# Start-up and tail of the pipelined router/projection kernel: which piece takes the pre-turned path, how the first two pairs are transposed, where the condition and expert weights are split, and how the last image is stored

A Trainium2 kernel in raw Bass, reviewed for correctness before it was run.

## The reference

~~~python
import numpy as np
import jax
import jax.numpy as jnp
def _softmax(x, axis=-1):
    return jax.nn.softmax(x, axis=axis)
def _gelu(x):
    return jax.nn.gelu(x, approximate=True)
def _silu(x):
    return jax.nn.silu(x)
def _sigmoid(x):
    return jax.nn.sigmoid(x)
def _layernorm(x, axis=-1, eps=1e-05):
    m = jnp.mean(x, axis=axis, keepdims=True)
    v = jnp.var(x, axis=axis, keepdims=True)
    return (x - m) / jnp.sqrt(v + eps)
def _scatter_add(tgt, idx, src, axis=0):
    return tgt.at[idx].add(src)
def _segment_sum(src, seg, n):
    return jax.ops.segment_sum(src, seg, n)
kernel_name = 'mk_adaln_ffn_d1_seqx_r2_8be9c0'
def setup_inputs(seed: int=0):
    np.random.seed(seed)
    _w = jnp.asarray
    def _rec_inputs():
        import jax
        import jax.numpy as jnp
        _rk = jax.random.key(seed)
        x = -7.109e-05 + 0.9999 * jax.random.normal(jax.random.fold_in(_rk, 1), (64, 128, 2048), jnp.float32)
        _lenS = 128 - jax.random.randint(jax.random.fold_in(_rk, 7), (64,), 0, max(1, 128 // 4) + 1, jnp.int32)
        _lenS2 = 128 - jax.random.randint(jax.random.fold_in(_rk, 8), (64,), 0, max(1, 128 // 4) + 1, jnp.int32)
        itok_B_0_15 = jax.random.randint(jax.random.fold_in(_rk, 11), (64,), 0, 16, jnp.int32)
        return (x, itok_B_0_15)
    x, itok_B_0_15 = _rec_inputs()
    def _L0_cond_setup():
        import jax, jax.numpy as jnp
        import numpy as np
        B, C, T = (64, 128, 2048)
        S, D = (16, 128)
        key = jax.random.key(seed)
        k1, k2, k3 = jax.random.split(key, 3)
        x = jax.random.normal(k1, (B, C, T), dtype=jnp.float32)
        condition = jax.random.randint(k2, (B,), 0, S, dtype=jnp.int64)
        bound = float(np.sqrt(6.0 / C))
        weights = jax.random.uniform(k3, (S, C, D), dtype=jnp.float32, minval=-bound, maxval=bound)
        return {'x': x, 'condition': condition, 'weights': weights}
    _L0_cond_all = _L0_cond_setup()
    _L0_cond_in = {k: v for k, v in _L0_cond_all.items() if k in ('weights',)}
    del _L0_cond_all
    def _L0_ffn_setup():
        import jax, jax.numpy as jnp
        import numpy as np
        K_TOP = 8
        key = jax.random.key(seed)
        k1, k2, k3 = jax.random.split(key, 3)
        B, S, H, E = (4, 2048, 2048, 64)
        hidden_states = jax.random.normal(k1, (B, S, H), dtype=jnp.float32)
        router_weight = jax.random.normal(k2, (E, H), dtype=jnp.float32)
        router_bias = jnp.zeros((E,), dtype=jnp.float32)
        expert_bias = jax.random.normal(k3, (E, H), dtype=jnp.float32) * 0.1
        return {'hidden_states': hidden_states, 'router_weight': router_weight, 'router_bias': router_bias, 'expert_bias': expert_bias}
    _L0_ffn_all = _L0_ffn_setup()
    _L0_ffn_in = {k: v for k, v in _L0_ffn_all.items() if k in ('router_weight', 'router_bias', 'expert_bias')}
    del _L0_ffn_all
    return {'x': x, 'itok_B_0_15': itok_B_0_15, 'L0_cond_weights': _L0_cond_in['weights'], 'L0_ffn_router_weight': _L0_ffn_in['router_weight'], 'L0_ffn_router_bias': _L0_ffn_in['router_bias'], 'L0_ffn_expert_bias': _L0_ffn_in['expert_bias']}
def reference(x, itok_B_0_15, L0_cond_weights, L0_ffn_router_weight, L0_ffn_router_bias, L0_ffn_expert_bias):
    import jax
    import jax.numpy as jnp
    def _L0_cond_ref(x, condition, weights):
        import jax, jax.numpy as jnp
        import numpy as np
        B, C, T = (64, 128, 2048)
        S, D = (16, 128)
        W = weights[condition]
        return jnp.einsum('bct,bcd->bdt', x, W)
    def _L0_ffn_ref(hidden_states, router_weight, router_bias, expert_bias):
        import jax, jax.numpy as jnp
        import numpy as np
        K_TOP = 8
        B, S, H = hidden_states.shape
        E = router_weight.shape[0]
        T = B * S
        flat = hidden_states.reshape(T, H)
        logits = jnp.einsum('th,eh->te', flat, router_weight) + router_bias
        scores = jax.nn.softmax(logits, axis=-1)
        topk_w, topk_idx = jax.lax.top_k(scores, K_TOP)
        w_sum = topk_w.sum(axis=-1, keepdims=True)
        w_dense = jnp.zeros((T, E), dtype=scores.dtype).at[jnp.arange(T)[:, None], topk_idx].add(topk_w)
        bias_mix = jnp.einsum('te,eh->th', w_dense, expert_bias)
        out = flat * w_sum + bias_mix
        return out.reshape(B, S, H)
    x = x + _L0_ffn_ref(_L0_cond_ref(x, itok_B_0_15, L0_cond_weights), L0_ffn_router_weight, L0_ffn_router_bias, L0_ffn_expert_bias)
    return x
_drawn_inputs = setup_inputs
def setup_inputs(seed=0):
    import zlib
    import numpy as np
    out = dict(_drawn_inputs(seed))
    spreads = {'L0_ffn_router_bias': (0.0, 0.1)}
    factors = {}
    for name, (base, spread) in spreads.items():
        noise = np.random.default_rng([zlib.crc32(name.encode()), seed]).standard_normal(out[name].shape)
        drawn = base * np.exp(spread * noise) if base else spread * noise
        out[name] = jnp.asarray(drawn.astype(out[name].dtype))
    for name, factor in factors.items():
        out[name] = (out[name] * factor).astype(out[name].dtype)
    return out
~~~

## The kernel before

This version passed the check below.

~~~python
from contextlib import ExitStack
import concourse.bass as bass
from concourse import mybir
F32 = mybir.dt.float32
F32R = mybir.dt.float32r
I32 = mybir.dt.int32
ALU = mybir.AluOpType
ACT = mybir.ActivationFunctionType
AX = mybir.AxisListType
P = 128
PIECE = 512
LOWEST = -3.0e38
XRING = 8
UNROLL = 4
TURNED = 1
def adaln_router(nc, x, condition, weights, router_weight, router_bias, expert_bias, out):
    B, C, T = x.shape
    S, _, D = weights.shape
    E = router_weight.shape[0]
    PIECES = T // PIECE
    SLOTS = 2 * PIECES
    BLOCKS = PIECE // P
    TB = T // P
    HALF = T // 2
    PH = PIECES // 2
    PLAIN = PIECES - 1
    RUN = P
    GROUPS = C // 32
    LOOPS = B // 2 // UNROLL - 1
    assert C == P and D == P and E == 64 and B % (2 * UNROLL) == 0 and PIECES == 4
    with ExitStack() as ctx:
        def sb(name, shape, dt=F32):
            return ctx.enter_context(nc.sbuf_tensor(name, shape, dt))
        def bank(name):
            return ctx.enter_context(nc.psum_tensor(name, [P, PIECE], F32))
        def sem(name):
            return ctx.enter_context(nc.semaphore(name))
        ident = sb("ident", [P, P])
        cond_sb = sb("cond_sb", [1, B], I32)
        bias_sb = sb("bias_sb", [P, E])
        router_hl = sb("router_hl", [P, TB, 2, E], F32R)
        expert_hl = sb("expert_hl", [P, T], F32R)
        w_all_hl = sb("w_all_hl", [P, 2, S, D], F32R)
        x_sb = sb("x_sb", [P, XRING, T])
        x_turn = sb("x_turn", [P, 2, 2, GROUPS, RUN])
        x_hi = sb("x_hi", [P, 2, T], F32R)
        x_lo = sb("x_lo", [P, 2, T], F32R)
        out_sb = sb("out_sb", [P, 2, T])
        w_sb = sb("w_sb", [P, 4, D])
        w_hl = sb("w_hl", [P, 8, 2, D], F32R)
        xt_hi = sb("xt_hi", [P, 2, BLOCKS, 2, P], F32R)
        xt_lo = sb("xt_lo", [P, 2, BLOCKS, 2, P], F32R)
        kept_t_hi = sb("kept_t_hi", [P, 2, 2, P], F32R)
        kept_t_lo = sb("kept_t_lo", [P, 2, 2, P], F32R)
        w_sum = sb("w_sum", [P, 2, 2])
        zt_sb = sb("zt_sb", [P, 2, P])
        z_sb = sb("z_sb", [P, 2, E])
        logits = sb("logits", [P, 2, E])
        rest = sb("rest", [P, 2, E])
        top8 = sb("top8", [P, 2, 8])
        neg_max = sb("neg_max", [P, 2])
        e_all = sb("e_all", [P, 2, E])
        e_rest = sb("e_rest", [P, 2, E])
        e_kept = sb("e_kept", [P, 2, E])
        sums = sb("sums", [P, 2, 2])
        inv_sums = sb("inv_sums", [P, 2, 2])
        kept_twice = sb("kept_twice", [P, 2, 2, E])
        w_all = out_sb[:, 0, :].rearrange("p (s d) -> p s d", s=S)
        expert_sb = out_sb[:, 1, :]
        router_sb = x_sb[0:E, XRING - 1, :]
        xt_ps = [bank(f"xt_ps{i}") for i in range(4)]
        p_ps = [bank(f"p_ps{i}") for i in range(2)]
        zt_ps = bank("zt_ps")
        scores_ps = bank("scores_ps")
        z_ps = scores_ps[:, 0:4 * E]
        logits_ps = scores_ps[:, 4 * E:6 * E]
        kept_t_ps = scores_ps[:, 0:2 * P]
        x_loaded = [sem(f"x_loaded{i}") for i in range(XRING)]
        first_half_loaded = [sem(f"first_half_loaded{i}") for i in range(2)]
        x_turn_loaded = [sem(f"x_turn_loaded{i}") for i in range(2)]
        out_stored = [sem(f"out_stored{i}") for i in range(2)]
        router_loaded = sem("router_loaded")
        w_loaded = sem("w_loaded")
        expert_loaded = sem("expert_loaded")
        bias_loaded = sem("bias_loaded")
        cond_loaded = sem("cond_loaded")
        ident_zero = sem("ident_zero")
        ident_ready = sem("ident_ready")
        router_in_ps = sem("router_in_ps")
        router_hi_ready = sem("router_hi_ready")
        router_ready = sem("router_ready")
        expert_hi_ready = sem("expert_hi_ready")
        expert_ready = sem("expert_ready")
        w_all_hi_ready = sem("w_all_hi_ready")
        w_all_ready = sem("w_all_ready")
        x_lo_ready = sem("x_lo_ready")
        xt_in_ps = sem("xt_in_ps")
        relaid_in_ps = sem("relaid_in_ps")
        xt_hi_ready = sem("xt_hi_ready")
        xt_lo_ready = sem("xt_lo_ready")
        p_ready = sem("p_ready")
        finished = sem("finished")
        routed = sem("routed")
        x_hi_ready = sem("x_hi_ready")
        w_hl_ready = sem("w_hl_ready")
        w_ready = sem("w_ready")
        zt_ready = sem("zt_ready")
        z_in_ps = sem("z_in_ps")
        z_ready = sem("z_ready")
        logits_in_ps = sem("logits_in_ps")
        logits_ready = sem("logits_ready")
        top8_ready = sem("top8_ready")
        rest_ready = sem("rest_ready")
        neg_max_ready = sem("neg_max_ready")
        exp_ready = sem("exp_ready")
        e_kept_ready = sem("e_kept_ready")
        inv_ready = sem("inv_ready")
        kept_ready = sem("kept_ready")
        w_sum_ready = sem("w_sum_ready")
        kept_t_in_ps = sem("kept_t_in_ps")
        kept_t_hi_ready = sem("kept_t_hi_ready")
        kept_t_ready = sem("kept_t_ready")
        def is_loop(m):
            return not isinstance(m, int)
        def wait(eng, s, value):
            if is_loop(value) or value > 0:
                eng.wait_ge(s, value)
        def steps(eng, step):
            for j in range(-UNROLL, 0):
                i = UNROLL + j
                step(0, j, True, i >= 1, i >= 2)
            with eng.Fori(0, LOOPS) as m:
                for j in range(UNROLL):
                    step(m, j, True, True, True)
            step(LOOPS, 0, False, True, True)
            step(LOOPS, 1, False, False, True)
        def first(m, o):
            return not is_loop(m) and 4 * m + o == 0
        def loads(m, o, r):
            return 16 * (m + (2 * o + r) // XRING + 1)
        block = ctx.enter_context(nc.Block())
        @block.sync
        def _(sp):
            def load(m, o, r):
                b = 8 * m + 2 * o + r
                wait(sp, finished, PIECES * (b - XRING + 1))
                place = (2 * o + r) % XRING
                sp.dma_start(x_sb[:, place, :], x[b, :, :]).then_inc(x_loaded[place], 16)
            def store(m, o, r):
                b = 8 * m + 2 * o + r
                for h in range(2):
                    sp.wait_ge(finished, PIECES * b + PH * (h + 1))
                    sp.dma_start(out[b, :, h * HALF:(h + 1) * HALF],
                                 out_sb[:, r, h * HALF:(h + 1) * HALF]).then_inc(out_stored[r], 16)
            x_pairs = x.rearrange("(i r) (g c) t -> i c (r g) t", r=2, c=32)
            def load_turned(m, o):
                i = 4 * m + o
                wait(sp, relaid_in_ps, 2 * (i - 1))
                for a in range(GROUPS):
                    t0 = TURNED * PIECE + a * RUN
                    sp.dma_start(x_turn[32 * a:32 * (a + 1), o % 2, :, :, :].rearrange("p r g s -> p (r g) s"),
                                 x_pairs[i, :, :, t0:t0 + RUN]).then_inc(x_turn_loaded[o % 2], 16)
            sp.dma_start(router_sb, router_weight).then_inc(router_loaded, 16)
            for h, landed in ((0, first_half_loaded), (1, x_loaded)):
                for r in range(2):
                    cols = slice(h * HALF, (h + 1) * HALF)
                    sp.dma_start(x_sb[:, r, cols], x[r, :, cols]).then_inc(landed[r], 16)
                if h == 0:
                    load_turned(0, 0)
            sp.dma_start(cond_sb[:, :], condition).then_inc(cond_loaded, 16)
            sp.dma_start(w_all, weights.rearrange("s c d -> c s d")).then_inc(w_loaded, 16)
            load(0, 1, 0)
            load(0, 1, 1)
            load_turned(0, 1)
            sp.dma_start(bias_sb[:, :], router_bias.to_broadcast([P, E])).then_inc(bias_loaded, 16)
            for r in range(2):
                sp.dma_start(expert_sb[r * E:(r + 1) * E, :], expert_bias).then_inc(expert_loaded, 16)
            load(0, 2, 0)
            load(0, 2, 1)
            load_turned(0, 2)
            sp.wait_ge(router_in_ps, 1)
            for r in range(2):
                load(0, 3, r)
                if r == 0:
                    load_turned(0, 3)
                store(0, 0, r)
            with sp.Fori(0, LOOPS) as m:
                for i in range(UNROLL, 2 * UNROLL):
                    for r in range(2):
                        load(m, i, r)
                        if r == 0:
                            load_turned(m, i)
                        store(m, i - 3, r)
            for o in range(1, UNROLL):
                for r in range(2):
                    store(LOOPS, o, r)
            for s in out_stored:
                sp.wait_ge(s, 16 * B)
        @block.tensor
        def _(pe):
            def transposes(m, o, v):
                r, n = v % 2, v // 2
                if n == TURNED:
                    return
                if first(m, o) and n == 0:
                    pe.wait_ge(first_half_loaded[r], 16)
                if n == (PH if first(m, o) else 0):
                    pe.wait_ge(x_loaded[(2 * o + r) % XRING], loads(m, o, r))
                wait(pe, xt_lo_ready, SLOTS * (4 * m + o) + v - 3)
                for q in range(BLOCKS):
                    c0 = n * PIECE + q * P
                    last = pe.transpose(xt_ps[v % 4][:, q * P:(q + 1) * P],
                                        x_sb[:, (2 * o + r) % XRING, c0:c0 + P], ident[:, :])
                last.then_inc(xt_in_ps, 1)
            def route(m, o, n):
                i = 4 * m + o
                if n == 0:
                    wait(pe, zt_ready, i)
                pe.wait_ge(xt_lo_ready, SLOTS * i + 2 * n + 2)
                for q in range(BLOCKS):
                    t = n * BLOCKS + q
                    for xt in (xt_hi, xt_lo):
                        last = pe.matmul(zt_ps[:, 0:2 * P],
                                         router_hl[:, t, :, :].rearrange("p a e -> p (a e)"),
                                         xt[:, n % 2, q, :, :].rearrange("p r c -> p (r c)"),
                                         start=(t == 0 and xt is xt_hi),
                                         stop=(t == TB - 1 and xt is xt_lo))
                last.then_inc(routed, 1)
            def turn_z(m, o):
                i = 4 * m + o
                wait(pe, kept_t_ready, i)
                wait(pe, logits_ready, i)
                pe.wait_ge(zt_ready, i + 1)
                for r in range(2):
                    last = pe.transpose(z_ps[:, r * 2 * E:(r + 1) * 2 * E], zt_sb[:, r, :], ident[:, :])
                last.then_inc(z_in_ps, 1)
            def score(m, o):
                i = 4 * m + o
                pe.wait_ge(w_ready, 2 * i + 2)
                pe.wait_ge(z_ready, i + 1)
                for r in range(2):
                    last = pe.matmul(logits_ps[:, r * E:(r + 1) * E], w_sb[:, (2 * o + r) % 4, :],
                                     z_sb[:, r, :], start=True, stop=True)
                last.then_inc(logits_in_ps, 1)
            def turn_kept(m, o):
                i = 4 * m + o
                pe.wait_ge(kept_ready, 2 * i + 2)
                for r in range(2):
                    last = pe.transpose(kept_t_ps[:, r * P:(r + 1) * P],
                                        kept_twice[:, r, :, :].rearrange("p a e -> p (a e)"), ident[:, :])
                last.then_inc(kept_t_in_ps, 1)
            def project(m, o, v):
                r, n = v // PIECES, v % PIECES
                b = 8 * m + 2 * o + r
                pe.wait_ge(x_lo_ready, PIECES * b + n + 1)
                wait(pe, finished, PIECES * b + n - 1)
                acc = p_ps[n % 2][:, :]
                cols = slice(n * PIECE, (n + 1) * PIECE)
                w = w_hl[:, (2 * o + r) % 8, :, :]
                if n == 0:
                    pe.wait_ge(w_hl_ready, b + 1)
                pe.matmul(acc, w[:, 0, :], x_hi[:, r, cols], start=True, stop=False)
                pe.matmul(acc, w[:, 0, :], x_lo[:, r, cols], start=False, stop=False)
                pe.matmul(acc, w[:, 1, :], x_hi[:, r, cols], start=False, stop=False)
                if v == 0:
                    pe.wait_ge(kept_t_ready, 4 * m + o + 1)
                pe.matmul(acc, kept_t_hi[:, o % 2, r, :], expert_hl[:, cols], start=False, stop=False)
                pe.matmul(acc, kept_t_lo[:, o % 2, r, :], expert_hl[:, cols],
                          start=False, stop=True).then_inc(p_ready, 1)
            pe.wait_ge(ident_ready, 1)
            pe.wait_ge(router_loaded, 16)
            for t in range(TB):
                q = t % (TB // 2)
                if t // BLOCKS == TURNED:
                    block_of_router = router_sb[:, TURNED * PIECE:(TURNED + 1) * PIECE].rearrange(
                        "e (k j) -> e j k", k=P)[:, t % BLOCKS, :]
                else:
                    block_of_router = router_sb[:, t * P:(t + 1) * P]
                last = pe.transpose(p_ps[t // (TB // 2)][:, q * E:(q + 1) * E], block_of_router, ident[0:E, 0:E])
            last.then_inc(router_in_ps, 1)
            def step(m, j, new, mid, old):
                i = UNROLL + j
                for v in range(SLOTS):
                    if new:
                        transposes(m, i, v)
                    if mid and v == 3:
                        score(m, i - 1)
                    if mid and v == 7:
                        turn_kept(m, i - 1)
                    if old:
                        if i == 2 and v == 0:
                            pe.wait_ge(expert_ready, 1)
                        project(m, i - 2, v)
                    if mid and v == 1:
                        turn_z(m, i - 1)
                    if mid and v == 0:
                        route(m, i - 1, PIECES - 1)
                    if new and v in ((2, 4, 6) if old else (3, 5, 7)):
                        if i == 0 and v == 3:
                            pe.wait_ge(router_ready, 2)
                        route(m, i, v // 2 - 1)
            steps(pe, step)
        @block.scalar
        def _(act):
            def xt_high(m, o, v):
                r, n = v % 2, v // 2
                i = 4 * m + o
                if n == TURNED:
                    act.wait_ge(relaid_in_ps, 2 * i + v - 2 * TURNED + 1)
                else:
                    act.wait_ge(xt_in_ps, 2 * PLAIN * i + (v if n < TURNED else v - 2) + 1)
                wait(act, routed, PIECES * i + n - 1)
                act.copy(xt_hi[:, n % 2, :, r, :],
                         xt_ps[v % 4][:, :].rearrange("p (q c) -> p q c", c=P)).then_inc(xt_hi_ready, 1)
            def x_high(m, o, r, h):
                b = 8 * m + 2 * o + r
                act.wait_ge(x_loaded[(2 * o + r) % XRING], loads(m, o, r))
                wait(act, p_ready, PIECES * (b - 1))
                cols = slice(h * HALF, (h + 1) * HALF)
                act.copy(x_hi[:, r, cols], x_sb[:, (2 * o + r) % XRING, cols]).then_inc(x_hi_ready, 1)
            def zt_copy(m, o):
                i = 4 * m + o
                act.wait_ge(routed, PIECES * (i + 1))
                act.copy(zt_sb[:, :, :], zt_ps[:, 0:2 * P].rearrange("p (r c) -> p r c", r=2)).then_inc(zt_ready, 1)
            def exponentials(m, o):
                i = 4 * m + o
                wait(act, inv_ready, i)
                act.wait_ge(neg_max_ready, i + 1)
                for r in range(2):
                    act.activation(e_all[:, r, :], logits[:, r, :], ACT.Exp, bias=neg_max[:, r:r + 1],
                                   accum_out=sums[:, 1, r:r + 1]).then_inc(exp_ready, 1)
                act.wait_ge(rest_ready, 2 * i + 2)
                for r in range(2):
                    act.activation(e_rest[:, r, :], rest[:, r, :], ACT.Exp,
                                   bias=neg_max[:, r:r + 1]).then_inc(exp_ready, 1)
            def kept_high(m, o):
                i = 4 * m + o
                wait(act, p_ready, SLOTS * (i - 1))
                act.wait_ge(kept_t_in_ps, i + 1)
                act.copy(kept_t_hi[:, o % 2, :, :],
                         kept_t_ps.rearrange("p (r c) -> p r c", r=2)).then_inc(kept_t_hi_ready, 1)
            def norm(m, o):
                i = 4 * m + o
                wait(act, kept_t_in_ps, i)
                act.wait_ge(inv_ready, i + 1)
                for r in range(2):
                    act.mul(kept_twice[:, r, :, :], e_kept[:, r, :].unsqueeze(1).to_broadcast([P, 2, E]),
                            inv_sums[:, 0, r:r + 1]).then_inc(kept_ready, 1)
                wait(act, finished, SLOTS * (i - 1))
                for r in range(2):
                    act.mul(w_sum[:, o % 2, r:r + 1], sums[:, 0, r:r + 1],
                            inv_sums[:, 1, r:r + 1]).then_inc(w_sum_ready, 1)
            act.wait_ge(router_in_ps, 1)
            for g in range(2):
                act.copy(router_hl[:, g * TB // 2:(g + 1) * TB // 2, 0, :],
                         p_ps[g][:, :].rearrange("p (t e) -> p t e", e=E)).then_inc(router_hi_ready, 1)
            def step(m, j, new, mid, old):
                i = UNROLL + j
                for v in range(SLOTS):
                    if i == 0 and v == 7:
                        act.wait_ge(w_loaded, 16)
                        act.copy(w_all_hl[:, 0, :, :], w_all).then_inc(w_all_hi_ready, 1)
                    if i == 1 and v == 4:
                        act.wait_ge(expert_loaded, 32)
                        act.copy(expert_hl[:, :], expert_sb).then_inc(expert_hi_ready, 1)
                    if mid and v == 1:
                        zt_copy(m, i - 1)
                    if new:
                        xt_high(m, i, v)
                    if mid and v == 6:
                        norm(m, i - 1)
                    if mid and v == 7:
                        kept_high(m, i - 1)
                    if old and v in (0, 2):
                        x_high(m, i - 2, 1, v // 2)
                    if mid and v in (5, 6):
                        x_high(m, i - 1, 0, v - 5)
                    if mid and v == 4:
                        exponentials(m, i - 1)
            steps(act, step)
        @block.vector
        def _(dve):
            def xt_low(m, o, v):
                r, n = v % 2, v // 2
                dve.wait_ge(xt_hi_ready, SLOTS * (4 * m + o) + v + 1)
                dve.tensor_tensor(xt_lo[:, n % 2, :, r, :], xt_ps[v % 4][:, :].rearrange("p (q c) -> p q c", c=P),
                                  xt_hi[:, n % 2, :, r, :].bitcast(F32), ALU.subtract).then_inc(xt_lo_ready, 1)
            def relay(m, o, v):
                r = v % 2
                i = 4 * m + o
                if v == 2 * TURNED:
                    dve.wait_ge(x_turn_loaded[o % 2], 16 * GROUPS * (2 * m + o // 2 + 1))
                wait(dve, xt_lo_ready, SLOTS * i + v - 3)
                dve.transpose(xt_ps[v % 4][:, :].rearrange("p (q g c) -> p q g c", g=GROUPS, c=32),
                              x_turn[:, o % 2, r, :, :].rearrange("p g (c q) -> p q g c", c=32)
                              ).then_inc(relaid_in_ps, 1)
            def z_sum(m, o):
                dve.wait_ge(z_in_ps, 4 * m + o + 1)
                dve.tensor_reduce(z_sb[:, :, :], z_ps.rearrange("p (r a e) -> p r e a", r=2, a=2),
                                  AX.X, ALU.add).then_inc(z_ready, 1)
            def add_bias(m, o):
                i = 4 * m + o
                dve.wait_ge(logits_in_ps, i + 1)
                wait(dve, exp_ready, 4 * i)
                dve.tensor_tensor(logits[:, :, :], logits_ps.rearrange("p (r e) -> p r e", r=2),
                                  bias_sb[:, :].unsqueeze(1).to_broadcast([P, 2, E]),
                                  ALU.add).then_inc(logits_ready, 1)
            def top(m, o):
                for r in range(2):
                    dve.max(top8[:, r, :], logits[:, r, :]).then_inc(top8_ready, 1)
                dve.wait_ge(top8_ready, 2 * (4 * m + o) + 2)
                dve.tensor_scalar(neg_max[:, :], top8[:, :, 0], -1.0, None,
                                  ALU.mult).then_inc(neg_max_ready, 1)
                for r in range(2):
                    dve.match_replace(rest[:, r, :], top8[:, r, :], logits[:, r, :],
                                      LOWEST).then_inc(rest_ready, 1)
            def keep(m, o):
                i = 4 * m + o
                dve.wait_ge(exp_ready, 4 * i + 4)
                for r in range(2):
                    dve.scalar_tensor_tensor(e_kept[:, r, :], e_all[:, r, :], 1.0, e_rest[:, r, :],
                                             ALU.mult, ALU.subtract,
                                             accum_out=sums[:, 0, r:r + 1]).then_inc(e_kept_ready, 1)
                dve.wait_ge(e_kept_ready, 2 * i + 2)
                dve.reciprocal(inv_sums[:, :, :], sums[:, :, :]).then_inc(inv_ready, 1)
            def kept_low(m, o):
                dve.wait_ge(kept_t_hi_ready, 4 * m + o + 1)
                dve.tensor_tensor(kept_t_lo[:, o % 2, :, :],
                                  kept_t_ps.rearrange("p (r c) -> p r c", r=2),
                                  kept_t_hi[:, o % 2, :, :].bitcast(F32), ALU.subtract).then_inc(kept_t_ready, 1)
            def finish(m, o, v):
                r, n = v // PIECES, v % PIECES
                cols = slice(n * PIECE, (n + 1) * PIECE)
                if v == 0:
                    dve.wait_ge(w_sum_ready, 2 * (4 * m + o) + 2)
                if n == 0:
                    wait(dve, out_stored[r], 32 * (4 * m + o))
                dve.wait_ge(p_ready, SLOTS * (4 * m + o) + v + 1)
                dve.scalar_tensor_tensor(out_sb[:, r, cols], p_ps[n % 2][:, :], w_sum[:, o % 2, r:r + 1],
                                         x_sb[:, (2 * o + r) % XRING, cols],
                                         ALU.mult, ALU.add).then_inc(finished, 1)
            for g in range(2):
                dve.wait_ge(router_hi_ready, g + 1)
                dve.tensor_tensor(router_hl[:, g * TB // 2:(g + 1) * TB // 2, 1, :],
                                  p_ps[g][:, :].rearrange("p (t e) -> p t e", e=E),
                                  router_hl[:, g * TB // 2:(g + 1) * TB // 2, 0, :].bitcast(F32),
                                  ALU.subtract).then_inc(router_ready, 1)
            def step(m, j, new, mid, old):
                i = UNROLL + j
                for v in range(SLOTS):
                    if i == 1 and v == 0:
                        dve.wait_ge(w_all_hi_ready, 1)
                        dve.tensor_tensor(w_all_hl[:, 1, :, :], w_all, w_all_hl[:, 0, :, :].bitcast(F32),
                                          ALU.subtract).then_inc(w_all_ready, 1)
                    if i == 1 and v == 5:
                        dve.wait_ge(expert_hi_ready, 1)
                        dve.tensor_tensor(expert_hl[E:2 * E, :], expert_sb[E:2 * E, :],
                                          expert_hl[E:2 * E, :].bitcast(F32),
                                          ALU.subtract).then_inc(expert_ready, 1)
                    if new:
                        xt_low(m, i, v)
                    if mid and v == 7:
                        kept_low(m, i - 1)
                    if mid and v == 2:
                        z_sum(m, i - 1)
                    if mid and v == 3:
                        if i == 1:
                            dve.wait_ge(bias_loaded, 16)
                        add_bias(m, i - 1)
                        dve.wait_ge(logits_ready, 4 * m + i)
                    if mid and v == 5:
                        keep(m, i - 1)
                    if old:
                        if i == 2 and v == 0:
                            dve.wait_ge(w_all_ready, 1)
                            dve.wait_ge(expert_ready, 1)
                        finish(m, i - 2, v)
                    if mid and v == 3:
                        top(m, i - 1)
                    if new and (v + 2) // 2 == TURNED:
                        relay(m, i, v + 2)
            steps(dve, step)
        @block.gpsimd
        def _(pool):
            pool.memset(ident[:, :], 0.0).then_inc(ident_zero, 1)
            pool.wait_ge(ident_zero, 1)
            pool.affine_select(out=ident[:, :], in_=ident[:, :], compare_op=ALU.not_equal, fill=1.0, base=0,
                               pattern=[[-1, P]], channel_multiplier=1).then_inc(ident_ready, 1)
            pool.wait_ge(cond_loaded, 16)
            pool.wait_ge(w_all_ready, 1)
            def pick_weights(m, o, r):
                b = 8 * m + 2 * o + r
                w = w_hl[:, (2 * o + r) % 8, :, :]
                wait(pool, p_ready, PIECES * (b - 7))
                s = pool.value_load(cond_sb[0:1, bass.ds(b, 1)], min_val=0, max_val=S - 1)
                pool.tensor_copy(w, w_all_hl[:, :, bass.ds(s, 1), :].rearrange("p h a d -> p h (a d)")
                                 .bitcast(F32)).then_inc(w_hl_ready, 1)
                pool.wait_ge(w_hl_ready, b + 1)
                wait(pool, logits_in_ps, 4 * m + o - 1)
                pool.tensor_tensor(w_sb[:, (2 * o + r) % 4, :], w[:, 0, :].bitcast(F32),
                                   w[:, 1, :].bitcast(F32), ALU.add).then_inc(w_ready, 1)
            def x_low(m, o, r):
                b = 8 * m + 2 * o + r
                for n in range(PIECES):
                    cols = slice(n * PIECE, (n + 1) * PIECE)
                    if n % PH == 0:
                        pool.wait_ge(x_hi_ready, 2 * b + n // PH + 1)
                    pool.tensor_tensor(x_lo[:, r, cols], x_sb[:, (2 * o + r) % XRING, cols],
                                       x_hi[:, r, cols].bitcast(F32), ALU.subtract).then_inc(x_lo_ready, 1)
            def step(m, j, new, mid, old):
                i = UNROLL + j
                if old:
                    x_low(m, i - 2, 1)
                if new:
                    for r in range(2):
                        pick_weights(m, i, r)
                if mid:
                    x_low(m, i - 1, 0)
            steps(pool, step)
_INS = ["x", "itok_B_0_15", "L0_cond_weights", "L0_ffn_router_weight", "L0_ffn_router_bias", "L0_ffn_expert_bias"]
def kernel(**inputs):
    import numpy as np
    import concourse.bacc as bacc
    from concourse.bass_utils import run_bass_kernel_spmd
    nc = bacc.Bacc("TRN2", target_bir_lowering=False, num_devices=1)
    arrays, aps = {}, []
    for name in _INS:
        a = np.ascontiguousarray(inputs[name])
        if a.ndim == 1:
            a = a.reshape(1, -1)
        arrays[name] = a
        aps.append(nc.dram_tensor(name, a.shape, mybir.dt.from_np(a.dtype), kind="ExternalInput").ap())
    shape = inputs["x"].shape
    aps.append(nc.dram_tensor("out", shape, F32, kind="ExternalOutput").ap())
    adaln_router(nc, *aps)
    r = run_bass_kernel_spmd(nc, [arrays], core_ids=[0])
    return r.results[0]["out"]
~~~

## The change

The change shortens the pipeline's fill and drain. The first `EARLY` = 2 pairs transpose all four pieces on the tensor engine, so no pre-turned DMA stands ahead of the first loads. From pair 2 on, the last piece (`TURNED` = 3) goes through the DMA-turned buffer and the DVE block transpose. The hi/lo split of the condition weights and the low-part subtract of the expert bias move to GpSimd, which splits only the picked weight and keeps the full fp32 copy for scoring. The last image is stored piece by piece as it finishes.

~~~diff
--- before.py
+++ after.py
@@ -11,9 +11,10 @@
 PIECE = 512
 LOWEST = -3.0e38
 XRING = 8
 UNROLL = 4
-TURNED = 1
+EARLY = 2
+TURNED = 3
 def adaln_router(nc, x, condition, weights, router_weight, router_bias, expert_bias, out):
     B, C, T = x.shape
     S, _, D = weights.shape
     E = router_weight.shape[0]
@@ -39,9 +40,9 @@
         cond_sb = sb("cond_sb", [1, B], I32)
         bias_sb = sb("bias_sb", [P, E])
         router_hl = sb("router_hl", [P, TB, 2, E], F32R)
         expert_hl = sb("expert_hl", [P, T], F32R)
-        w_all_hl = sb("w_all_hl", [P, 2, S, D], F32R)
+        w_all = sb("w_all", [P, S, D])
         x_sb = sb("x_sb", [P, XRING, T])
         x_turn = sb("x_turn", [P, 2, 2, GROUPS, RUN])
         x_hi = sb("x_hi", [P, 2, T], F32R)
         x_lo = sb("x_lo", [P, 2, T], F32R)
@@ -64,9 +65,8 @@
         e_kept = sb("e_kept", [P, 2, E])
         sums = sb("sums", [P, 2, 2])
         inv_sums = sb("inv_sums", [P, 2, 2])
         kept_twice = sb("kept_twice", [P, 2, 2, E])
-        w_all = out_sb[:, 0, :].rearrange("p (s d) -> p s d", s=S)
         expert_sb = out_sb[:, 1, :]
         router_sb = x_sb[0:E, XRING - 1, :]
         xt_ps = [bank(f"xt_ps{i}") for i in range(4)]
         p_ps = [bank(f"p_ps{i}") for i in range(2)]
@@ -78,8 +78,9 @@
         x_loaded = [sem(f"x_loaded{i}") for i in range(XRING)]
         first_half_loaded = [sem(f"first_half_loaded{i}") for i in range(2)]
         x_turn_loaded = [sem(f"x_turn_loaded{i}") for i in range(2)]
         out_stored = [sem(f"out_stored{i}") for i in range(2)]
+        last_stored = sem("last_stored")
         router_loaded = sem("router_loaded")
         w_loaded = sem("w_loaded")
         expert_loaded = sem("expert_loaded")
         bias_loaded = sem("bias_loaded")
@@ -90,10 +91,8 @@
         router_hi_ready = sem("router_hi_ready")
         router_ready = sem("router_ready")
         expert_hi_ready = sem("expert_hi_ready")
         expert_ready = sem("expert_ready")
-        w_all_hi_ready = sem("w_all_hi_ready")
-        w_all_ready = sem("w_all_ready")
         x_lo_ready = sem("x_lo_ready")
         xt_in_ps = sem("xt_in_ps")
         relaid_in_ps = sem("relaid_in_ps")
         xt_hi_ready = sem("xt_hi_ready")
@@ -135,8 +134,10 @@
             step(LOOPS, 0, False, True, True)
             step(LOOPS, 1, False, False, True)
         def first(m, o):
             return not is_loop(m) and 4 * m + o == 0
+        def early(m, o):
+            return not is_loop(m) and 4 * m + o < EARLY
         def loads(m, o, r):
             return 16 * (m + (2 * o + r) // XRING + 1)
         block = ctx.enter_context(nc.Block())
         @block.sync
@@ -154,9 +155,9 @@
                                  out_sb[:, r, h * HALF:(h + 1) * HALF]).then_inc(out_stored[r], 16)
             x_pairs = x.rearrange("(i r) (g c) t -> i c (r g) t", r=2, c=32)
             def load_turned(m, o):
                 i = 4 * m + o
-                wait(sp, relaid_in_ps, 2 * (i - 1))
+                wait(sp, relaid_in_ps, 2 * (i - EARLY - 1))
                 for a in range(GROUPS):
                     t0 = TURNED * PIECE + a * RUN
                     sp.dma_start(x_turn[32 * a:32 * (a + 1), o % 2, :, :, :].rearrange("p r g s -> p (r g) s"),
                                  x_pairs[i, :, :, t0:t0 + RUN]).then_inc(x_turn_loaded[o % 2], 16)
@@ -164,15 +165,12 @@
             for h, landed in ((0, first_half_loaded), (1, x_loaded)):
                 for r in range(2):
                     cols = slice(h * HALF, (h + 1) * HALF)
                     sp.dma_start(x_sb[:, r, cols], x[r, :, cols]).then_inc(landed[r], 16)
-                if h == 0:
-                    load_turned(0, 0)
-            sp.dma_start(cond_sb[:, :], condition).then_inc(cond_loaded, 16)
-            sp.dma_start(w_all, weights.rearrange("s c d -> c s d")).then_inc(w_loaded, 16)
             load(0, 1, 0)
             load(0, 1, 1)
-            load_turned(0, 1)
+            sp.dma_start(cond_sb[:, :], condition).then_inc(cond_loaded, 16)
+            sp.dma_start(w_all[:, :, :], weights.rearrange("s c d -> c s d")).then_inc(w_loaded, 16)
             sp.dma_start(bias_sb[:, :], router_bias.to_broadcast([P, E])).then_inc(bias_loaded, 16)
             for r in range(2):
                 sp.dma_start(expert_sb[r * E:(r + 1) * E, :], expert_bias).then_inc(expert_loaded, 16)
             load(0, 2, 0)
@@ -192,26 +190,35 @@
                             load_turned(m, i)
                         store(m, i - 3, r)
             for o in range(1, UNROLL):
                 for r in range(2):
-                    store(LOOPS, o, r)
-            for s in out_stored:
-                sp.wait_ge(s, 16 * B)
+                    if (o, r) != (UNROLL - 1, 1):
+                        store(LOOPS, o, r)
+            for n in range(PIECES):
+                cols = slice(n * PIECE, (n + 1) * PIECE)
+                sp.wait_ge(finished, PIECES * (B - 1) + n + 1)
+                sp.dma_start(out[B - 1, :, cols], out_sb[:, 1, cols]).then_inc(last_stored, 16)
+            sp.wait_ge(last_stored, 16 * PIECES)
+            for r in range(2):
+                sp.wait_ge(out_stored[r], 16 * (B - 2 * r))
         @block.tensor
         def _(pe):
             def transposes(m, o, v):
                 r, n = v % 2, v // 2
-                if n == TURNED:
+                if n == TURNED and not early(m, o):
                     return
                 if first(m, o) and n == 0:
                     pe.wait_ge(first_half_loaded[r], 16)
                 if n == (PH if first(m, o) else 0):
                     pe.wait_ge(x_loaded[(2 * o + r) % XRING], loads(m, o, r))
                 wait(pe, xt_lo_ready, SLOTS * (4 * m + o) + v - 3)
                 for q in range(BLOCKS):
                     c0 = n * PIECE + q * P
-                    last = pe.transpose(xt_ps[v % 4][:, q * P:(q + 1) * P],
-                                        x_sb[:, (2 * o + r) % XRING, c0:c0 + P], ident[:, :])
+                    block_of_x = x_sb[:, (2 * o + r) % XRING, c0:c0 + P]
+                    if n == TURNED:
+                        block_of_x = x_sb[:, (2 * o + r) % XRING, n * PIECE:(n + 1) * PIECE].rearrange(
+                            "c (k j) -> c j k", k=P)[:, q, :]
+                    last = pe.transpose(xt_ps[v % 4][:, q * P:(q + 1) * P], block_of_x, ident[:, :])
                 last.then_inc(xt_in_ps, 1)
             def route(m, o, n):
                 i = 4 * m + o
                 if n == 0:
@@ -235,9 +242,9 @@
                     last = pe.transpose(z_ps[:, r * 2 * E:(r + 1) * 2 * E], zt_sb[:, r, :], ident[:, :])
                 last.then_inc(z_in_ps, 1)
             def score(m, o):
                 i = 4 * m + o
-                pe.wait_ge(w_ready, 2 * i + 2)
+                pe.wait_ge(w_ready, 4 * i + 4)
                 pe.wait_ge(z_ready, i + 1)
                 for r in range(2):
                     last = pe.matmul(logits_ps[:, r * E:(r + 1) * E], w_sb[:, (2 * o + r) % 4, :],
                                      z_sb[:, r, :], start=True, stop=True)
@@ -280,13 +287,18 @@
             last.then_inc(router_in_ps, 1)
             def step(m, j, new, mid, old):
                 i = UNROLL + j
                 for v in range(SLOTS):
-                    if new:
+                    if new and i == 2 and v < 4:
+                        if v == 0:
+                            for ahead in range(4):
+                                transposes(m, i, ahead)
+                            turn_kept(m, 0)
+                    elif new:
                         transposes(m, i, v)
                     if mid and v == 3:
                         score(m, i - 1)
-                    if mid and v == 7:
+                    if mid and v == 7 and i != 1:
                         turn_kept(m, i - 1)
                     if old:
                         if i == 2 and v == 0:
                             pe.wait_ge(expert_ready, 1)
@@ -304,12 +316,14 @@
         def _(act):
             def xt_high(m, o, v):
                 r, n = v % 2, v // 2
                 i = 4 * m + o
-                if n == TURNED:
-                    act.wait_ge(relaid_in_ps, 2 * i + v - 2 * TURNED + 1)
+                if early(m, o):
+                    act.wait_ge(xt_in_ps, SLOTS * i + v + 1)
+                elif n == TURNED:
+                    act.wait_ge(relaid_in_ps, 2 * (i - EARLY) + v - 2 * TURNED + 1)
                 else:
-                    act.wait_ge(xt_in_ps, 2 * PLAIN * i + (v if n < TURNED else v - 2) + 1)
+                    act.wait_ge(xt_in_ps, 2 * EARLY + 2 * PLAIN * i + (v if n < TURNED else v - 2) + 1)
                 wait(act, routed, PIECES * i + n - 1)
                 act.copy(xt_hi[:, n % 2, :, r, :],
                          xt_ps[v % 4][:, :].rearrange("p (q c) -> p q c", c=P)).then_inc(xt_hi_ready, 1)
             def x_high(m, o, r, h):
@@ -356,12 +370,9 @@
                          p_ps[g][:, :].rearrange("p (t e) -> p t e", e=E)).then_inc(router_hi_ready, 1)
             def step(m, j, new, mid, old):
                 i = UNROLL + j
                 for v in range(SLOTS):
-                    if i == 0 and v == 7:
-                        act.wait_ge(w_loaded, 16)
-                        act.copy(w_all_hl[:, 0, :, :], w_all).then_inc(w_all_hi_ready, 1)
-                    if i == 1 and v == 4:
+                    if i == 1 and v == 5:
                         act.wait_ge(expert_loaded, 32)
                         act.copy(expert_hl[:, :], expert_sb).then_inc(expert_hi_ready, 1)
                     if mid and v == 1:
                         zt_copy(m, i - 1)
@@ -388,9 +399,9 @@
             def relay(m, o, v):
                 r = v % 2
                 i = 4 * m + o
                 if v == 2 * TURNED:
-                    dve.wait_ge(x_turn_loaded[o % 2], 16 * GROUPS * (2 * m + o // 2 + 1))
+                    dve.wait_ge(x_turn_loaded[o % 2], 16 * GROUPS * (2 * m + o // 2))
                 wait(dve, xt_lo_ready, SLOTS * i + v - 3)
                 dve.transpose(xt_ps[v % 4][:, :].rearrange("p (q g c) -> p q g c", g=GROUPS, c=32),
                               x_turn[:, o % 2, r, :, :].rearrange("p g (c q) -> p q g c", c=32)
                               ).then_inc(relaid_in_ps, 1)
@@ -447,17 +458,8 @@
                                   ALU.subtract).then_inc(router_ready, 1)
             def step(m, j, new, mid, old):
                 i = UNROLL + j
                 for v in range(SLOTS):
-                    if i == 1 and v == 0:
-                        dve.wait_ge(w_all_hi_ready, 1)
-                        dve.tensor_tensor(w_all_hl[:, 1, :, :], w_all, w_all_hl[:, 0, :, :].bitcast(F32),
-                                          ALU.subtract).then_inc(w_all_ready, 1)
-                    if i == 1 and v == 5:
-                        dve.wait_ge(expert_hi_ready, 1)
-                        dve.tensor_tensor(expert_hl[E:2 * E, :], expert_sb[E:2 * E, :],
-                                          expert_hl[E:2 * E, :].bitcast(F32),
-                                          ALU.subtract).then_inc(expert_ready, 1)
                     if new:
                         xt_low(m, i, v)
                     if mid and v == 7:
                         kept_low(m, i - 1)
@@ -471,14 +473,13 @@
                     if mid and v == 5:
                         keep(m, i - 1)
                     if old:
                         if i == 2 and v == 0:
-                            dve.wait_ge(w_all_ready, 1)
                             dve.wait_ge(expert_ready, 1)
                         finish(m, i - 2, v)
                     if mid and v == 3:
                         top(m, i - 1)
-                    if new and (v + 2) // 2 == TURNED:
+                    if new and (v + 2) // 2 == TURNED and not early(m, i):
                         relay(m, i, v + 2)
             steps(dve, step)
         @block.gpsimd
         def _(pool):
@@ -486,20 +487,27 @@
             pool.wait_ge(ident_zero, 1)
             pool.affine_select(out=ident[:, :], in_=ident[:, :], compare_op=ALU.not_equal, fill=1.0, base=0,
                                pattern=[[-1, P]], channel_multiplier=1).then_inc(ident_ready, 1)
             pool.wait_ge(cond_loaded, 16)
-            pool.wait_ge(w_all_ready, 1)
+            pool.wait_ge(w_loaded, 16)
             def pick_weights(m, o, r):
                 b = 8 * m + 2 * o + r
                 w = w_hl[:, (2 * o + r) % 8, :, :]
+                full = w_sb[:, (2 * o + r) % 4, :]
+                wait(pool, logits_in_ps, 4 * m + o - 1)
                 wait(pool, p_ready, PIECES * (b - 7))
                 s = pool.value_load(cond_sb[0:1, bass.ds(b, 1)], min_val=0, max_val=S - 1)
-                pool.tensor_copy(w, w_all_hl[:, :, bass.ds(s, 1), :].rearrange("p h a d -> p h (a d)")
-                                 .bitcast(F32)).then_inc(w_hl_ready, 1)
-                pool.wait_ge(w_hl_ready, b + 1)
-                wait(pool, logits_in_ps, 4 * m + o - 1)
-                pool.tensor_tensor(w_sb[:, (2 * o + r) % 4, :], w[:, 0, :].bitcast(F32),
-                                   w[:, 1, :].bitcast(F32), ALU.add).then_inc(w_ready, 1)
+                for place in (full, w[:, 0, :]):
+                    pool.tensor_copy(place, w_all[:, bass.ds(s, 1), :].rearrange("p a d -> p (a d)")).then_inc(w_ready, 1)
+                pool.wait_ge(w_ready, 2 * b + 2)
+                pool.tensor_tensor(w[:, 1, :], full, w[:, 0, :].bitcast(F32),
+                                   ALU.subtract).then_inc(w_hl_ready, 1)
+            def expert_low():
+                pool.wait_ge(expert_hi_ready, 1)
+                pool.wait_ge(w_hl_ready, 4)
+                pool.tensor_tensor(expert_hl[E:2 * E, :], expert_sb[E:2 * E, :],
+                                   expert_hl[E:2 * E, :].bitcast(F32), ALU.subtract).then_inc(expert_ready, 1)
+                pool.wait_ge(expert_ready, 1)
             def x_low(m, o, r):
                 b = 8 * m + 2 * o + r
                 for n in range(PIECES):
                     cols = slice(n * PIECE, (n + 1) * PIECE)
@@ -513,8 +521,10 @@
                     x_low(m, i - 2, 1)
                 if new:
                     for r in range(2):
                         pick_weights(m, i, r)
+                if i == 1:
+                    expert_low()
                 if mid:
                     x_low(m, i - 1, 0)
             steps(pool, step)
 _INS = ["x", "itok_B_0_15", "L0_cond_weights", "L0_ffn_router_weight", "L0_ffn_router_bias", "L0_ffn_expert_bias"]
~~~

## The check

The check is the build for the chip, then a run in the instruction-level simulator with its race detector on. The run must end, and the outputs must be finite and agree with the reference within bounds. The ways it can end:

A. it passes
B. a data race: two accesses to the same memory (SBUF, PSUM or DRAM) that nothing orders, a PSUM bank conflict among them
C. a semaphore race: a wait that different increments can meet, or an increment or clear that is not ordered with a wait and can change what the wait sees
D. deadlock or hang: instructions wait on each other for ever, whether the build finds the cycle, the simulator stops, or the run times out
E. NaN or inf turns up in an output or on the way
F. wrong values: finite, but they differ from the reference by more than the check allows
G. a read of memory that was never written or still holds another tile's data, or an access out of bounds
H. the build refuses the kernel: no space, an operand or instruction that the hardware rules do not allow, or a check of the builder such as low-precision accumulation
I. the chip stops the program with an error

## The review, before the run

**Column order of the turned piece.** The relay gives `xt_ps[k, q, ch] = x[ch, 1536 + 4k + q]`. The early PE path views the piece as `"c (k j) -> c j k"` and takes `[:, q, :]`, which is the same order. The router rows are permuted by the same `TURNED` test, for t = 12..15. All three agree.

**Counts of `xt_in_ps` and `relaid_in_ps`.**
- Pairs 0 and 1 give 8 increments each, later pairs 6 each. For i ≥ 2, slot v needs 16 + 6(i−2) + v + 1, which equals `2 * EARLY + 2 * PLAIN * i + v + 1`.
- Relays start at pair 2. Slot 6 of pair i is increment 2(i−2)+1, as `xt_high` waits.

**`x_turn` buffers.**
- Pair i reuses the buffer of pair i−2, whose second relay is increment 2(i−3). This is `2 * (i - EARLY - 1)`.
- Each load adds 64 to `x_turn_loaded[o % 2]`. Pair 2 waits 64, pair 4 waits 128 and pair 8 waits 256, matching `2 * m + o // 2`. The next load cannot start before that wait has been met.

**`xt_ps` banks.** Relays now write banks 2 and 3 at DVE v = 4, 5, and wait for slot g−4's `xt_lo_ready`. PE slot 2 of the next pair waits for 8i+7, which covers slot 6's ACT and DVE reads. No bank is shared without an order.

**Reordered start at i = 2.**
- PE issues `transposes(2, 0..3)` and then `turn_kept(m, 0)`. The fourth transpose needs `xt_lo_ready` ≥ 16, which is DVE `xt_low(1,7)`.
- DVE issues that before `kept_low(0)`, and ACT issues `xt_high(1,7)` before `kept_high(0)`.
- `xt_high(1,7)` needs `routed` ≥ 6, and PE has reached 7 by the end of step 1.
- `project(0,0)` then waits for `kept_t_ready`, which now depends only on `turn_kept(0)`, already issued. There is no cycle.
- `turn_kept` for pair 0 runs once, because the v = 7 call is skipped for i = 1. The `scores_ps` bank is free then, since `kept_ready` follows `add_bias(0)`.

**Pool chain.**
- `w_ready` gains 2 per image and 4 per pair, so `score` waiting `4 * i + 4` is right. `wait_ge(w_ready, 2 * b + 2)` orders the two copies before the subtract.
- `w_hl` slots are freed by `p_ready` ≥ 4(b−7). `w_sb` slots are freed for PE by `logits_in_ps` ≥ i−1.
- `expert_low` waits for `w_hl_ready` ≥ 4, met by four picks. It also waits for `expert_hi_ready` from ACT step 1, v = 5, and nothing before that on ACT needs a later Pool instruction. PE and DVE wait `expert_ready` before reading `expert_hl` and before overwriting `out_sb[:, 1]`.

**Least trusted place.** The subtract in `pick_weights` reads `full`, and the copy for image b+4 overwrites it. `score` waits for the copies, not for this subtract's own increment. The subtract and the later copy both run on Pool and touch the same partitions. Between them lies Pool's own wait for image b+1's `w_ready`, raised by instructions behind the subtract in the same queue. In-order completion closes the hazard.

**Tail.** `out_stored[0]` reaches 32·32 = 1024 and `out_stored[1]` reaches 31·32 = 992, as `16 * (B - 2 * r)` says. Four last pieces give 64 on `last_stored`. Each store waits `4 * 63 + n + 1` on `finished`.

**First-half loads.** Pair 0 waits `first_half_loaded` at n = 0 and `x_loaded` at n = 2, so piece 3 is covered. Other engines reach the first half only behind PE.

**Space and rules.** A private 8 KiB `w_all` replaces the 16 KiB `w_all_hl`, so SBUF use falls. GpSimd touches no PSUM. The F32-to-F32R copy and subtract on Pool have the same operand dtypes as instructions already in the passing version. The strided PE operand matches the router's own strided transposes.

**Numerics.** `w_sb` is now the exact weight rather than hi + lo. The high part is now rounded by a Pool copy instead of an ACT copy. The low part is the remainder of whatever was stored, so the split stays consistent.

Chances: A 0.88, B 0.05, C 0.01, D 0.02, E 0.005, F 0.015, G 0.005, H 0.01, I 0.005.

Forecast: A

## The result

The version passed the check. It also gave the right result on a Trainium2 chip.

## An earlier try

An earlier version of this change failed with a data race:

~~~text
RaceCondition: Serialization hazard (Pool instruction with Q7 core 4 reading SBUF partitions 64-79 then Pool instruction with Q7 core 0 reading SBUF partitions 64-79): the earlier instruction is Pool instruction #19 and engine Pool is only synchronized with Pool instructions through #18 when the current instruction issues; two Q7 cores both reading, or both writing, the same 16 SBUF partitions at the same time can corrupt data and hang the Pool engine (seen on trn2 hardware). Make the Pool engine wait for the earlier instruction's completion before it issues the current one.
Earlier instruction:
I-3199 :  PL TensorTensor wait:S[w_hi_ready]>=4 out=[dt.float32r@w_hl_set+896:[[2048, 128], [1, 128]]] in=[dt.float32@w_sb_set+384:[[512, 128], [1, 128]], dt.float32@w_hl_set+768:[[2048, 128], [1, 128]]] op=AluOpType.subtract  update:S[w_hl_ready]++1
Current instruction:
I-3201 :  PL TensorTensor wait:S[expert_hi_ready]>=1 out=[dt.float32r@expert_hl_set+131072:[[2048, 64], [1, 2048]]] in=[dt.float32@out_sb_set+264192:[[4096, 64], [1, 2048]], dt.float32@expert_hl_set+131072:[[2048, 64], [1, 2048]]] op=AluOpType.subtract  update:S[expert_ready]++1
~~~

From that version to this one:

~~~diff
--- before.py
+++ after.py
@@ -92,7 +92,6 @@
         router_ready = sem("router_ready")
         expert_hi_ready = sem("expert_hi_ready")
         expert_ready = sem("expert_ready")
-        w_hi_ready = sem("w_hi_ready")
         x_lo_ready = sem("x_lo_ready")
         xt_in_ps = sem("xt_in_ps")
         relaid_in_ps = sem("relaid_in_ps")
@@ -244,7 +243,7 @@
                 last.then_inc(z_in_ps, 1)
             def score(m, o):
                 i = 4 * m + o
-                pe.wait_ge(w_ready, 2 * i + 2)
+                pe.wait_ge(w_ready, 4 * i + 4)
                 pe.wait_ge(z_ready, i + 1)
                 for r in range(2):
                     last = pe.matmul(logits_ps[:, r * E:(r + 1) * E], w_sb[:, (2 * o + r) % 4, :],
@@ -494,19 +493,20 @@
                 b = 8 * m + 2 * o + r
                 w = w_hl[:, (2 * o + r) % 8, :, :]
                 full = w_sb[:, (2 * o + r) % 4, :]
+                wait(pool, logits_in_ps, 4 * m + o - 1)
+                wait(pool, p_ready, PIECES * (b - 7))
                 s = pool.value_load(cond_sb[0:1, bass.ds(b, 1)], min_val=0, max_val=S - 1)
-                wait(pool, logits_in_ps, 4 * m + o - 1)
-                pool.tensor_copy(full, w_all[:, bass.ds(s, 1), :].rearrange("p a d -> p (a d)")).then_inc(w_ready, 1)
-                wait(pool, p_ready, PIECES * (b - 7))
-                pool.wait_ge(w_ready, b + 1)
-                pool.tensor_copy(w[:, 0, :], full).then_inc(w_hi_ready, 1)
-                pool.wait_ge(w_hi_ready, b + 1)
+                for place in (full, w[:, 0, :]):
+                    pool.tensor_copy(place, w_all[:, bass.ds(s, 1), :].rearrange("p a d -> p (a d)")).then_inc(w_ready, 1)
+                pool.wait_ge(w_ready, 2 * b + 2)
                 pool.tensor_tensor(w[:, 1, :], full, w[:, 0, :].bitcast(F32),
                                    ALU.subtract).then_inc(w_hl_ready, 1)
             def expert_low():
                 pool.wait_ge(expert_hi_ready, 1)
+                pool.wait_ge(w_hl_ready, 4)
                 pool.tensor_tensor(expert_hl[E:2 * E, :], expert_sb[E:2 * E, :],
                                    expert_hl[E:2 * E, :].bitcast(F32), ALU.subtract).then_inc(expert_ready, 1)
+                pool.wait_ge(expert_ready, 1)
             def x_low(m, o, r):
                 b = 8 * m + 2 * o + r
                 for n in range(PIECES):
~~~

## Why

**Pool instructions on different partition ranges.** This is the place the earlier try decides. The subtract I-3199 waits `S[w_hi_ready]>=4`. That version waited for `b + 1`, so it is image 3, and it runs on 128 partitions. The next subtract, I-3201, is `expert_low`, on 64 partitions from partition 64: its output offset 131072 is 64 × 2048. The message has core 4 read partitions 64-79 for the first and core 0 read them for the second, so queue order does not separate the two. The Trainium skill, "GPSIMD Engine Reference", says the same in general: consecutive Pool instructions are no barrier between cores.

The present version closes both sides:
- `pool.wait_ge(w_hl_ready, 4)` stands before the subtract. Step 0 picks images 0 and 1 and step 1 picks 2 and 3, one increment each, so 4 includes image 3's subtract.
- `pool.wait_ge(expert_ready, 1)` stands after it, ahead of `x_low(m, i - 1, 0)`, which is again on 128 partitions.

The message reports only the leading side. A version with just one of the two waits was not run. Apart from `value_load`, which reads one partition, every other Pool instruction on a tensor covers all 128 partitions, so among those each core stays on its own 16 and meets its work in order.

**`w_ready` counted twice per image.** Two copies per image raise it, so pair i ends at 4i + 4, the value in `pe.wait_ge(w_ready, 4 * i + 4)`. Later copies cannot supply that count early, because image b waits `pool.wait_ge(w_ready, 2 * b + 2)` before its subtract, and the next image's copies are behind that. With the old `2 * i + 2`, pair 0 would pass at 2, after image 0's copies alone, and PE could read image 1's `w_sb` slot before it is written (not run).

**`turn_kept` moved behind four transposes.** In PE order, `transposes(2, 0..3)` come first, then `turn_kept(m, 0)`, then `project(m, 0, 0)`. Slots 0 to 3 need `xt_lo_ready` up to 16, which DVE reaches with `xt_low(1,7)`, before `kept_low(0)`.

Four is the limit. Slot 4 needs 17, that is `xt_low(2,0)`. DVE issues that after `kept_low(0)`, which waits for ACT's `kept_high(0)`, which waits for `turn_kept(0)`. A fifth transpose ahead of it would close a cycle (not run).

**`w_all` in memory of its own.** Picks now read the raw weights through the whole loop. `w_all = sb("w_all", [P, S, D])` removes the alias with `out_sb[:, 0]`. Kept there, `finish` would write outputs over weights still needed (not run).

**The turned piece.** Pairs 0 and 1 raise `xt_in_ps` 8 times each and later pairs 6 times. For i = 2, `2 * EARLY + 2 * PLAIN * i` is 4 + 12 = 16, the count already given. Relays start at pair 2, so `relaid_in_ps` uses `i - EARLY`, and pair 4's turned load waits for 2, the relays of pair 2, which used the same buffer. The early path's `"c (k j) -> c j k"` gives the relay's column order, which the permuted router rows need.

**What stays open.** The pass and the failed try show the Pool waits, as a group with the reshaped copy chain, to be enough for the check. They do not isolate one line. Whether the start or the tail became faster is not shown.

## On a chip

A simulator pass settles neither timing nor how a real Pool engine behaves where the race model is incomplete. Here a right result on a Trainium2 chip is also reported, but repeatability and speed are not shown. That two Q7 cores both reading, or both writing, the same partitions at the same time can corrupt data and hang the Pool engine rests on the tool message.

## The review in hindsight

The forecast was right, and the counts behind it hold: `4 * i + 4`, the 16 at pair 2, and the absence of a cycle at the moved `turn_kept`.

It passed lightly over the riskiest lines. Of `expert_low` it says that it "waits for `w_hl_ready` ≥ 4, met by four picks", which shows only that the wait can be satisfied, not what it protects. It never mentions the trailing `pool.wait_ge(expert_ready, 1)`. The slice `expert_hl[E:2 * E, :]` starts at partition 64 between two instructions on all 128, and that mismatch was readable in the code.

Its least trusted place, the reuse of `full`, was a same-core case. "In-order completion closes the hazard" is too broad as a rule for Pool: it rests there on the wait for image b+1's `w_ready` between them, as the preceding words say. Applied to `expert_low` without its waits, the same sentence would have cleared the version that failed.

## What to carry to other kernels

When work moves to GpSimd, list the start partition and partition count of each neighbouring Pool instruction. Where the start partitions differ and the ranges share partitions, put a completion wait or an explicit drain before and after the odd one, since queue order does not hold the Q7 cores apart even for two reads. When a semaphore comes to be raised twice per item, recompute every wait on it, on other engines as well.
